# A change to a kernel

A Trainium2 kernel in raw Bass. Each change is traced through the code before it is run; then its result is given, and at the end why.

## The inputs

From the reference program:

~~~python
kernel_name = 'mk_conv_preact_d2_conv_nchw256_r2_a3f990'
~~~

The reference program's inputs, by name, type and shape:

~~~text
x: float32 [4, 128, 96, 96]
L0_conv_qkv_w: float32 [256, 128]
L0_conv_qkv_conv_w: float32 [256, 1, 3, 3]
L0_conv_conv5_w: float32 [128, 1, 3, 3]
L0_conv_conv7_w: float32 [128, 1, 3, 3]
L0_conv_conv9_w: float32 [128, 1, 3, 3]
L0_conv_proj_w: float32 [128, 128]
L0_conv_temperature: float32 [1, 8, 1, 1]
L1_conv_w1: float32 [128, 128, 3, 3]
L1_conv_gamma1: float32 [128]
L1_conv_beta1: float32 [128]
L1_conv_w2: float32 [128, 128, 3, 3]
L1_conv_gamma2: float32 [128]
L1_conv_beta2: float32 [128]
~~~

## The kernel

This version passes the check below. Parts that the changes do not touch are left out, as marked.

~~~python
from contextlib import ExitStack
import numpy as np
import concourse.bass as bass
from concourse import mybir
F32 = mybir.dt.float32
F16 = mybir.dt.float16
BF16 = mybir.dt.bfloat16
ALU = mybir.AluOpType
ACT = mybir.ActivationFunctionType
AX = mybir.AxisListType
ds = bass.ds
NIMG, C, H, W = 4, 128, 96, 96
HW = H * W
HEADS = 8
HD = C // HEADS
GC = 4
NG = C // GC
GPH = HD // GC
SB = 50
S2B = 2 * SB
WP = W + 2
ROWS = 4
CH = ROWS * W
NCH = H // ROWS
# ... lines 25 to 28 left out
MT, MPB, RUN = 7, 3, 4
# ... lines 30 to 32 left out
EDGES = (((0, 0), (SB // RUN, SB % RUN)), (((SB - 2) // RUN, (SB - 2) % RUN), ((S2B - 2) // RUN, (S2B - 2) % RUN)))
PADN = WP * WP
SLAB = NIMG * H // NG
GUARD = 1e-30
KEY_ROOM = 8.0
def constants():
# ... lines 39 to 55 left out
    def parts(a):
        hi = a.astype(np.float16)
# ... lines 58 to 82 left out
    null_cols = np.zeros((2, 2, 2, 2), np.float32)
    for side, first in enumerate((0, SB - 2)):
        rows = [first, first + 1, SB + first, SB + first + 1]
        null_cols[side] = np.linalg.eigh(project[np.ix_(rows, rows)])[1][:, :2].T.reshape(2, 2, 2)
# ... lines 87 to 100 left out
def block_stats_and_projections(nc, d, p):
    with ExitStack() as ctx:
        def sb(name, shape, dt=F32):
            return ctx.enter_context(nc.sbuf_tensor(name, shape, dt))
        def sem(name):
            return ctx.enter_context(nc.semaphore(name))
        QCH = 4
        NPC = NCH // QCH
        NBUF = 3
        NBK = 6
# ... lines 111 to 120 left out
        bias = sb("b1_bias", [C, NIMG, 2])
# ... lines 122 to 134 left out
        psum_k = [ctx.enter_context(nc.psum_tensor(f"b1_pk{i}", [C, 512], F32)) for i in range(NBK)]
# ... lines 136 to 167 left out
        def key_chunk(b, k):
            piece, v, pos = piece_of(k)
            return b * NCH + piece * QCH + pos
        @block.sync
        def _(sp):
# ... lines 173 to 175 left out
            for dst, src in ((wk, d["wk"]), (key_taps, d["key_taps"]), (eye, d["eye"]), (wk_t, d["wk_t"]),
                             (gmean, d["group_mean"]), (wv_t, d["wv_t"])):
                sp.dma_start(dst[:], src).then_inc(s_w, 16)
# ... lines 179 to 181 left out
            for dst, src in ((first, d["first_of_group"]), (p["kraw"], d["key_taps_by_row"]), (p["qraw"], d["query_taps_by_row"]),
                             (p["qpart"], d["map_part"]), (p["kpart"], d["key_part"])):
                sp.dma_start(dst[:], src).then_inc(s_raw, 16)
            for n in range(NIMG * NPC):
                b, piece = n // NPC, n % NPC
# ... lines 187 to 195 left out
        def _(pool):
# ... lines 197 to 210 left out
            for raw, scale, n, reps, high, part, out in (
# ... lines 212 to 214 left out
                wait(G.tensor_tensor(raw_v, raw_v, scale[:].unsqueeze(2).broadcast_to([n, C, reps]), ALU.mult))
                wait(G.tensor_copy(high[:], raw[:]))
                wait(G.tensor_tensor(raw[:], raw[:], high[:], ALU.subtract))
                wait(G.tensor_scalar(high[:], high[:], part[:, 0:1], None, ALU.mult))
                wait(G.tensor_scalar(raw[:], raw[:], part[:, 1:2], None, ALU.mult))
                wait(G.tensor_tensor(out[:], raw[:], high[:], ALU.add))
        @block.vector
        def _(dve):
# ... lines 223 to 241 left out
            dve.sem_inc(s_rows, 1)
            def stats(b, first, last):
# ... lines 244 to 251 left out
                dve.sem_inc(s_mean, 1)
            def deviation(b):
# ... lines 254 to 257 left out
                wait(V.tensor_tensor(col[:, 2:3], col[:, 1:2], mv[:, 1:2], ALU.add))
                dve.sem_inc(s_mean, 1)
            def variance(b):
                dve.wait_ge(s_var, b * 2 + 2)
                V.tensor_scalar(col[:, 3:4], psum_s[:, 0:1], 1e-5, None, ALU.add).then_inc(s_root_in, 1)
            def image_weights(b):
# ... lines 264 to 266 left out
                wait(V.tensor_scalar(col[:, 5:6], col[:, 5:6], -0.5, 1.5, ALU.mult, ALU.add))
# ... lines 268 to 272 left out
                dve.sem_inc(s_wb, 1)
            def image_bias(b):
                dve.wait_ge(s_bsum, b + 1)
                V.tensor_copy(bias[:, b, :], psum_s[:, 0:2]).then_inc(s_bias, 1)
            stats(0, 0, 6)
            dve.wait_ge(s_rsum, 1)
            for k, (n, scale) in enumerate(((KROWS, p["kscale"]), (MROWS, p["qscale"]))):
                wait(V.reciprocal(scale[:], psum_t[0:n, k * C:(k + 1) * C]))
            dve.sem_inc(s_scale, 1)
# ... lines 282 to 287 left out
            for b in range(NIMG):
                for k in range(2 * NCH):
                    piece, v, pos = piece_of(k)
# ... lines 291 to 297 left out
                    V.scalar_tensor_tensor(low, psum_k[g % NBK][:, 0:CH].rearrange("p (r c) -> p r c", c=W),
                                           bias[:, b, 0:1], high, ALU.add, ALU.subtract).then_inc(s_lo, 1)
# ... lines 300 to 310 left out
                    elif n == 1:
                        for j, row in enumerate((p["rstd"], p["nmr"])):
                            wait(V.tensor_tensor(spread[:, j, :, :], row[:].unsqueeze(2).broadcast_to([C, NIMG, NG]),
                                                 first[:].unsqueeze(1).broadcast_to([C, NIMG, NG]), ALU.mult))
                        dve.sem_inc(s_spread, 1)
                    elif n == 10:
                        dve.wait_ge(s_rsum, 2)
                        V.tensor_copy(p["row_stats"][:], psum_t[:, 0:2 * NIMG * NG])
        @block.scalar
        def _(act):
            act.wait_ge(s_zero, 1)
            for b in range(NIMG):
                for row in (0, WP - 1):
                    act.dma_start(d["vpad"][:, b * PADN + row * WP:b * PADN + (row + 1) * WP], zero[:]).then_inc(s_zs, 16)
# ... lines 325 to 329 left out
            for b in range(NIMG):
                act.wait_ge(s_bias, b + 1)
                for k in range(2 * NCH):
                    piece, v, pos = piece_of(k)
# ... lines 334 to 339 left out
                    src = psum_k[g % NBK][:, 0:CH].rearrange("p (r c) -> p r c", c=W)
                    rows = slice(pos * ROWS, (pos + 1) * ROWS)
                    dst = vout[:, n % NBUF, rows, 1:1 + W] if v else khl[:, n % NBUF, rows, 0, 1:1 + W]
                    nc.scalar.activation(dst, src, ACT.Identity, bias=bias[:, b, v:v + 1]).then_inc(s_hi, 1)
                    if v and pos == QCH - 1:
                        act.wait_ge(s_hi, g + 1)
                        at = b * PADN + (WP + piece * QCH * ROWS * WP)
# ... lines 347 to 352 left out
        def _(pe):
            def group_sum(b, which):
                pe.wait_ge(s_mean, b * 2 + which + 1)
                src = mv[:, 0:1] if which == 0 else col[:, 2:3]
                nc.tensor.matmul(psum_s[:, 0:1], gmean[:], src, start=True, stop=True).then_inc(s_var, 1)
# ... lines 358 to 368 left out
            for b in range(NIMG):
                for k in range(2 * NCH):
                    piece, v, pos = piece_of(k)
# ... lines 372 to 377 left out
                    elif k == SPREAD:
                        pe.wait_ge(s_spread, 1)
                        nc.tensor.matmul(psum_t[:, 0:2 * NIMG * NG], ones[:], spread[:].rearrange("p a b g -> p (a b g)"),
# ... lines 381 to 387 left out
                    at = (piece * QCH + pos) * CH
                    nc.tensor.matmul(psum_k[g % NBK][:, 0:CH], w_image[:, b % 2, v, :], x[:, b, at:at + CH],
                                     start=True, stop=True).then_inc(s_mm, 1)
def block_grams(nc, d, p):
    with ExitStack() as ctx:
        def sb(name, shape, dt=F32):
            return ctx.enter_context(nc.sbuf_tensor(name, shape, dt))
        def sem(name):
            return ctx.enter_context(nc.semaphore(name))
        CI = GC * NIMG
        NM = GC * 6
        xraw = sb("b2_xraw", [H, 2, CI * W])
        xh = [sb(f"b2_x{s}", [H, 2, NIMG, GC, W], F16) for s in "hl"]
        kt = sb("b2_kt", [H, 2, CI, 2, WP], F16)
        ya = [sb(f"b2_y{s}", [W, 2, NIMG * 2, SB + 2], F16) for s in "hl"]
        tm = [sb(f"b2_tm{s}", [W, 2, NM, MCOLS], F16) for s in "hl"]
        tk = [sb(f"b2_tk{s}", [H, 2, GC * 3, KCOLS], F16) for s in "hl"]
        rm = sb("b2_rm", [MROWS, 2, NM, MT], F16)
        rk = sb("b2_rk", [KROWS, 2, GC * 3, KT], F16)
        feat = sb("b2_feat", [W, 2, NIMG, S2B // RUN, 4 * HD, RUN], F16)
        edge = sb("b2_edge", [W, 2, 2, NIMG, HD, 2])
        eprod = sb("b2_eprod", [W, 4, 2, NIMG * HD * 2])
        esum = eprod[:, :, 0, :]
        enull = edge[:].rearrange("p a s b e r -> p (a s b e r)")[:, 0:4 * NIMG * HD].rearrange("p (a n) -> p a n", a=4)
        vin = sb("b2_vin", [C, 2, (SLAB + 2) * WP])
        vacc = sb("b2_vacc", [C, 2, SLAB * W])
        vtaps = sb("b2_vtaps", [C, 9])
        gout = sb("b2_gout", [2 * HD * RUN, NIMG, RUN, 4 * HD])
        gcor = sb("b2_gcor", [HD, NIMG * HD])
        ana = sb("b2_ana", [H, 2 * S2B], F16)
        map_place = sb("b2_map_place", [MROWS, NMB * W], F16)
        map_diag = sb("b2_map_diag", [MROWS, MT], F16)
        key_place = sb("b2_key_place", [KROWS, NKB * H], F16)
        key_diag = sb("b2_key_diag", [KROWS, KT], F16)
        null_cols = sb("b2_null", [W, 4, 2, 2])
        NB = 5
        HALF = SLAB // 2
        bank = [ctx.enter_context(nc.psum_tensor(f"b2_bank{i}", [C, 512], F32)) for i in range(NB)]
        gbank = ctx.enter_context(nc.psum_tensor("b2_gram", [C, 512], F32))
        vsum = ctx.enter_context(nc.psum_tensor("b2_value_sum", [C, 2, 512], F32))
        s_c = sem("b2_constants_in")
        s_z = sem("b2_pads_zeroed")
        s_xin = [sem(f"b2_x_rows_in{k}") for k in range(2)]
        s_kin = [sem(f"b2_key_rows_in{k}") for k in range(2)]
        s_vin = [sem(f"b2_value_slab_in{k}") for k in range(2)]
        s_xn = sem("b2_x_normalised")
        s_xh = sem("b2_x_hi")
        s_xl = sem("b2_x_lo")
        s_rm = sem("b2_map_taps_spread")
        s_rk = sem("b2_key_taps_spread")
# ... lines 438 to 444 stand in the diff
        s_edge = sem("b2_edge_null_parts")
        s_gram = sem("b2_gram_summed")
        s_gout = sem("b2_gram_copied")
        s_gst = sem("b2_gram_stored")
        s_carry = sem("b2_wait_carrier")
        NTK = -(-NKB // KPB)
        NTM = -(-NMB // MPB)
        SLOTS = (
            "u kg mq s1 tk",
            "kg s1 mq u tk",
# ... lines 455 to 462 stand in the diff
        row_end = []
        for c, kinds in enumerate(SLOTS):
            for kind in kinds.split():
                if kind == "tk":
                    jobs.append((kind, next(tk_jobs), 0))
                elif kind == "mq":
                    jobs.append((kind, next(mq_jobs), 0))
                else:
                    jobs.append((kind, (c - LAG[kind]) % GC, int(c < LAG[kind])))
            row_end.append(len(jobs) - 1)
        J = len(jobs)
        assert J == 3 * GC + NTM + NTK
        at = {(kind, c): n for n, (kind, c, old) in enumerate(jobs)}
        assert at["u", GC - 1] < at["mq", 0]
        builds = ("tk", "mq")
        LEAD = NTK + NTM
        MID, FIRST, LAST = "mid", "first", "last"
        def active(n, how):
            return not (how == FIRST and jobs[n][2]) and not (how == LAST and jobs[n][0] in builds)
        def count(n, how):
            return sum(active(m, how) for m in range(n + 1))
        def wait_done(eng, i, n, how):
            eng.wait_ge(s_dve, i * J + (count(n, how) + LEAD))
        def level(eng, s):
            done, full = (LEAD + count(J - 1, how) for how in (FIRST, MID))
            eng.wait_ge(s, done)
            eng.sem_inc(s, full - done)
        GPARTS = NIMG // 2 + 1
        GST = 16 * (RUN + 1)
# ... lines 492 to 497 stand in the diff
        block = ctx.enter_context(nc.Block())
        @block.sync
        def _(sp):
            for dst, src in ((ana, d["ana"]), (map_place, d["map_place"]), (key_place, d["key_place"]),
                             (map_diag, d["map_diag"]), (key_diag, d["key_diag"]), (vtaps, d["value_taps"])):
                sp.dma_start(dst[:], src).then_inc(s_c, 16)
            sp.dma_start(null_cols[:].rearrange("p a b c -> p (a b c)"),
                         d["null_cols"].partition_broadcast(W)).then_inc(s_c, 16)
            def load_rows(raw, rows, signal, i, slot):
                for im in range(NIMG):
                    sp.dma_start(raw[:, slot, im * GC * W:(im + 1) * GC * W].rearrange("h (c w) -> h c w", c=GC),
                                 rows[:, im, ds(i * GC, GC), :]).then_inc(signal[slot], 16)
            def load_keys(i, slot):
                for im in range(NIMG):
                    sp.dma_start(kt[:, slot, im * GC:(im + 1) * GC, :, :].rearrange("h c s w -> h c (s w)"),
                                 d["keys_rows"][:, im, ds(i * GC, GC), :]).then_inc(s_kin[slot], 16)
            def load_slab(start, slot):
                sp.dma_start(vin[:, slot, :], d["vpad"][:, ds(start, (SLAB + 2) * WP)]).then_inc(s_vin[slot], 16)
            for i in range(2):
                load_rows(xraw, d["x_rows"], s_xin, i, i)
                load_keys(i, i)
            for i in range(2):
                load_slab(i * SLAB * WP, i)
            def body(k, i, image, ahead):
                slot = k % 2
                if ahead:
                    sp.wait_ge(s_xl, i * NIMG + NIMG)
                    sp.sem_inc(s_carry, 1)
                    load_rows(xraw, d["x_rows"], s_xin, i + 2, slot)
# ... lines 527 to 533 stand in the diff
                    load_slab((i + 2) * (SLAB * WP) + image * (2 * WP), slot)
            def store_gram(head):
                sp.wait_ge(s_gout, head * GPARTS + (GPARTS + 1))
                sp.sem_inc(s_carry, 1)
                for r in range(RUN):
                    rows = slice(r * 2 * HD, (r + 1) * 2 * HD)
                    sp.dma_start(d["gram"][rows, ds(head * (NIMG * 4 * HD), NIMG * 4 * HD)].rearrange("f (b e) -> f b e", b=NIMG),
                                 gout[r::RUN, :, r, :]).then_inc(s_gst, 16)
                sp.dma_start(d["gcor"][:, ds(head * (NIMG * HD), NIMG * HD)], gcor[:]).then_inc(s_gst, 16)
            for i in range(PEEL):
                body(i, i, (i + 2) // (NG // NIMG), True)
            with sp.Fori(0, LOOPS) as hh:
                for k in range(PAIR):
                    if k == GPH:
                        store_gram(hh * 2)
                    body(PEEL + k, hh * PAIR + (PEEL + k), hh + (PEEL + k + 2) // (NG // NIMG), True)
                store_gram(hh * 2 + 1)
            for i in range(NG - GPH, NG):
                body(i, i, (i + 2) // (NG // NIMG), i + 2 < NG)
            store_gram(HEADS - 2)
            store_gram(HEADS - 1)
            for slot in range(2):
                sp.wait_ge(s_xin[slot], NG // 2 * LOAD)
                sp.wait_ge(s_kin[slot], NG // 2 * LOAD)
                sp.wait_ge(s_vin[slot], NG // 2 * 16)
                sp.wait_ge(s_vst[slot], NG // 2 * 16 + 16)
            sp.wait_ge(s_gst, HEADS * GST + GST)
        @block.gpsimd
        def _(pool):
# ... lines 563 to 571 stand in the diff
                                            ALU.subtract).then_inc(s_xl, 1)
            def spread_taps(i, slot):
                for r, diag, parts, n, signal in ((rm, map_diag, p["mparts"], NM, s_rm),
                                                  (rk, key_diag, p["kparts"], GC * 3, s_rk)):
                    rows, _, _, cols = r.shape
# ... lines 577 to 640 stand in the diff
            if kind == "s1":
                return (ya[part][:, c % 2, :, 1:1 + SB], b[0:W, 0:NIMG * S2B].rearrange("p (n w) -> p n w", w=SB))
            if kind in builds:
                return built(kind, c, part, (k + 1) % 2, b)
            g = k - old
            f = (0 if kind == "u" else HD) + part * 2 * HD + (g % GPH) * GC + c
            return (feat[:, (g // GPH) % 2, :, :, f, :].rearrange("h b n r -> h (b n) r"),
                    b[0:W, 0:NIMG * S2B].rearrange("h (m r) -> h m r", r=RUN))
        def built(kind, j, part, slot, b):
            wide, per, total, dst, n = {"mq": (MT, MPB, NMB, tm, NM), "tk": (KT, KPB, NKB, tk, GC * 3)}[kind]
            nb = min(per, total - j * per)
            return (dst[part][:, slot, :, j * per * wide:(j * per + nb) * wide].rearrange("p m (b o) -> p b m o", o=wide),
                    b[0:W, 0:nb * n * wide].rearrange("p (b m o) -> p b m o", b=nb, m=n))
        units = [[(2 * e + im, blk) for im in range(2) for blk in range(S2B // RUN)] for e in range(GPARTS - 1)]
        PER = 10
        START, COPY_AT, NULL_AT = [0, 6], [5, 11, 14], 12
        def chunk(k, n):
            return k % GPH * GC + sum(n > end for end in row_end) - 1
        lead = [("tk", j) for j in range(NTK)] + [("mq", j) for j in range(NTM)]
        @block.scalar
# ... lines 661 to 684 stand in the diff
                act.wait_ge(s_gram, head * GPARTS + (e + 1 + GPARTS))
                if e < GPARTS - 1:
                    ins = nc.scalar.copy(gout[:, 2 * e:2 * e + 2, :, :].rearrange("p b r f -> p b f r"),
                                         gbank[:].rearrange("p (b f r) -> p b f r", b=2, r=RUN))
                else:
                    ins = nc.scalar.copy(gcor[:], gbank[0:HD, 0:NIMG * HD])
# ... lines 691 to 702 stand in the diff
                    nc.scalar.copy(*target(n, 0, k)).then_inc(s_hi, 1)
# ... lines 704 to 711 stand in the diff
            body(0, 0, 0, FIRST)
            level(act, s_hi)
            for i in range(1, PEEL):
                body(i, i, 0, MID)
            with act.Fori(0, LOOPS) as hh:
                for k in range(PAIR):
                    body(PEEL + k, hh * PAIR + (PEEL + k), hh * (PAIR // 2), MID, hh * 2 + k // GPH)
            for i in range(NG - GPH, NG):
                body(i, i, 0, LAST if i + 1 == NG else MID, HEADS - 2)
            act.wait_ge(s_pe, TAIL + 1)
            nc.scalar.copy(*target(at["u", GC - 1], 0, NG)).then_inc(s_hi, 1)
            for e in range(GPARTS):
                copy_gram(HEADS - 1, e)
        @block.vector
        def _(dve):
            for k in range(2):
                dve.sem_inc(s_vst[k], 16)
# ... lines 729 to 746 stand in the diff
                high, _ = target(n, 0, k)
                nc.vector.tensor_tensor(out, src, high, ALU.subtract).then_inc(s_dve, 1)
            def body(k, i, pairs, how):
                m = 0
                for n in range(J):
                    if active(n, how):
# ... lines 753 to 761 stand in the diff
                nc.vector.tensor_tensor(out, src, high, ALU.subtract).then_inc(s_dve, 1)
            body(0, 0, 0, FIRST)
            level(dve, s_dve)
            for i in range(1, PEEL):
                body(i, i, 0, MID)
            with dve.Fori(0, LOOPS) as hh:
                for k in range(PAIR):
                    body(PEEL + k, hh * PAIR + (PEEL + k), hh * (PAIR // 2), MID)
            for i in range(NG - GPH, NG):
                body(i, i, 0, LAST if i + 1 == NG else MID)
            dve.wait_ge(s_hi, TAIL + 1)
            low(at["u", GC - 1], NG)
        @block.tensor
        def _(pe):
            pe.wait_ge(s_c, 7 * 16)
            def three(out, w_hi, w_lo, m_hi, m_lo, first, last):
                nc.tensor.matmul(out, w_hi, m_hi, start=first, stop=False)
                nc.tensor.matmul(out, w_hi, m_lo, start=False, stop=False)
                return nc.tensor.matmul(out, w_lo, m_hi, start=False, stop=last)
            def build(kind, j, b, slot):
                wide, per, total, n, place, r = {"mq": (MT, MPB, NMB, NM, map_place, rm),
                                                 "tk": (KT, KPB, NKB, GC * 3, key_place, rk)}[kind]
                for m in range(min(per, total - j * per)):
                    blk = j * per + m
                    ins = nc.tensor.matmul(b[0:W, m * n * wide:(m + 1) * n * wide], place[:, blk * W:(blk + 1) * W],
                                           r[:, slot, :, :].rearrange("p n o -> p (n o)"), start=True, stop=True)
                ins.then_inc(s_pe, 1)
            def run(n, k):
# ... lines 790 to 793 left out
                if kind == "s1":
                    for im in range(NIMG):
                        ins = three(b[0:W, im * S2B:(im + 1) * S2B], xh[0][:, slot, im, c, :], xh[1][:, slot, im, c, :],
                                    ana[:, 0:S2B], ana[:, S2B:], True, True)
                elif kind == "kg":
                    for im in range(NIMG):
                        for dj in range(3):
                            keys = [kt[:, slot, im * GC + c, q, dj:dj + W] for q in range(2)]
                            taps = [t[:, slot, c * 3 + dj, 0:S2B] for t in tk]
                            ins = three(b[0:W, im * S2B:(im + 1) * S2B], keys[0], keys[1], taps[0], taps[1],
                                        dj == 0, dj == 2)
                elif kind == "u":
# ... lines 806 to 813 left out
                ins.then_inc(s_pe, 1)
            def gram_part(head, parity, e, first, last):
                if first == 0:
                    pe.wait_ge(s_gout, head * GPARTS + (e + 1))
                for n, (im, blk) in list(enumerate(units[e]))[first:last]:
                    half = im % 2 * (4 * HD * RUN)
                    f = feat[:, parity, im, blk, :, :].rearrange("w f r -> w (f r)")
                    ins = nc.tensor.matmul(gbank[:, half:half + 4 * HD * RUN], f[:, 0:2 * HD * RUN], f,
                                           start=(blk == 0), stop=(blk == S2B // RUN - 1))
                    if n == len(units[e]) - 1:
                        ins.then_inc(s_gram, 1)
            def gram_null(head):
                pe.wait_ge(s_edge, head + 1)
                pe.wait_ge(s_gout, head * GPARTS + GPARTS)
                for im in range(NIMG):
                    for a in range(4):
                        f = enull[:, a, im * HD:(im + 1) * HD]
                        ins = nc.tensor.matmul(gbank[0:HD, im * HD:(im + 1) * HD], f, f, start=(a == 0), stop=(a == 3))
                ins.then_inc(s_gram, 1)
            before = {"u": "s1"}
            def body(k, i, pairs, how, gram=None):
                reached = [-J]
                def need(m):
                    if m > reached[0] and not (how == FIRST and (m < 0 or jobs[m][2])):
                        reached[0] = m
                        if m >= 0:
                            wait_done(pe, i, m, how)
                        else:
                            wait_done(pe, i - 1, m % J, MID)
                for n, (kind, c, old) in enumerate(jobs):
                    if active(n, how):
                        m = n - NB if n >= NB else max(m for m in range(J) if m % NB == n % NB) - J
                        while m >= 0 and not active(m, how):
                            m = m - NB if m >= NB else max(q for q in range(J) if q % NB == n % NB) - J
                        need(m)
                        if kind == "s1" and c == 0:
                            pe.wait_ge(s_xl, i * NIMG + NIMG)
                        if kind == "kg" and c == 0:
                            pe.wait_ge(s_kin[k % 2], pairs * LOAD + (k // 2 + 1) * LOAD)
                            need(at["tk", NTK - 1] - J)
                        if kind == "u" and not old and c == 0:
                            need(at["mq", NTM - 1] - J)
                        if kind in before:
                            m = at[before[kind], c]
                            need(m - J * (old - jobs[m][2]))
                        if kind in builds:
                            if c == 0:
                                pe.wait_ge(s_rk if kind == "tk" else s_rm, i + 2)
                            build(kind, c, bank[n % NB], (k + 1) % 2)
                        else:
                            run(n, k)
                    if gram is not None and n in row_end:
                        piece, parity = chunk(k, n), (k // GPH - 1) % 2
                        if piece == 0:
                            need(at["u", GC - 1])
                        for e, first in enumerate(START):
                            if first <= piece and (piece - first) * PER < len(units[e]):
                                gram_part(gram, parity, e, (piece - first) * PER, (piece - first + 1) * PER)
                        if piece == NULL_AT:
                            gram_null(gram)
            pe.sem_inc(s_gram, GPARTS)
# ... lines 875 to 880 left out
            pe.wait_ge(s_dve, LEAD)
            body(0, 0, 0, FIRST)
            pe.wait_ge(s_dve, LEAD + count(J - 1, FIRST))
# ... lines 884 to 897 left out
def block_attention(nc, d, p):
    with ExitStack() as ctx:
        def sb(name, shape, dt=F32):
            return ctx.enter_context(nc.sbuf_tensor(name, shape, dt))
        def sem(name):
            return ctx.enter_context(nc.semaphore(name))
# ... lines 904 to 916 left out
        scale = sb("b3_scale", [HD, 2, HEADS])
# ... lines 918 to 940 left out
        def _(sp):
# ... lines 942 to 950 left out
            for dst, src in small:
                sp.dma_start(dst, src).then_inc(s_in, 16)
            for dst, src in large:
                sp.dma_start(dst, src).then_inc(s_win, 16)
# ... lines 955 to 961 left out
        def _(dve):
# ... lines 963 to 984 left out
            dve.sem_inc(s_ga, 1)
# ... lines 986 to 997 left out
            dve.sem_inc(s_go, 1)
# ... lines 999 to 1007 left out
            dve.sem_inc(s_ga, 1)
# ... lines 1009 to 1012 left out
            dve.sem_inc(s_go, 1)
# ... lines 1014 to 1029 left out
        def _(pe):
# ... lines 1031 to 1046 left out
            pe.wait_ge(s_att, 16 * HEADS)
# ... lines 1048 to 1050 left out
def block_convolutions(nc, d, p):
    with ExitStack() as ctx:
        def sb(name, shape, dt=F32):
            return ctx.enter_context(nc.sbuf_tensor(name, shape, dt))
        def sem(name):
            return ctx.enter_context(nc.semaphore(name))
# ... lines 1057 to 1061 left out
        NPC = 8
# ... lines 1063 to 1078 left out
        RC = VSLOTS * VP
        RND = NCH // RC
        NBK = 3
# ... lines 1082 to 1105 left out
        s_carry = sem("b4_wait_carrier")
# ... lines 1107 to 1120 left out
        def _(sp):
# ... lines 1122 to 1126 left out
            with sp.Fori(1, NIMG * RND) as r:
                for k in range(VSLOTS):
                    sp.wait_ge(s_pm, r * RC + (k + 1 - VSLOTS) * VP)
                    sp.sem_inc(s_carry, 1)
# ... lines 1131 to 1137 left out
        def _(pool):
            nc.gpsimd.memset(sg[:], 0.0).then_inc(s_z, 1)
            def load_x(b):
                with pool.Fori(0, RND) as r:
                    piece = ds(r * (RC * CH), RC * CH)
                    pool.dma_start(xs[:, b % 2, piece], d["x_c"][:, b, piece]).then_inc(s_x[b - 1], 16)
                    pool.wait_ge(s_x[b - 1], r * 16 + 16)
                    pool.sem_inc(s_carry, 1)
            load_x(1)
            for b in range(2):
                with pool.Fori(0, RND) as r:
                    pool.wait_ge(s_x1, r * RC + (b * NCH + RC + NBK))
                    pool.sem_inc(s_carry, 1)
                    piece = ds(r * (RC * CH), RC * CH)
                    pool.dma_start(d["x1"][:, b, piece], xs[:, b, piece]).then_inc(s_xst, 16)
                    pool.wait_ge(s_xst, r * 16 + (b * RND * 16 + 16))
                    pool.sem_inc(s_carry, 1)
# ... lines 1155 to 1158 left out
            for b, q in list(early) + late:
                if (b, q) in late:
                    pool.wait_ge(s_out[pieces.index((b + 2, q))], 16)
                pool.dma_start(x1_of(b, q), d["x1"][:, b, q * FQ:(q + 1) * FQ]).then_inc(s_back[b * NPC + q], 16)
        @block.scalar
        def _(act):
            act.wait_ge(s_z, 1)
            def root(n, dst, src):
                act.wait_ge(s_sq, n)
                nc.scalar.activation(dst, src, ACT.Sqrt).then_inc(s_sqd, 1)
# ... lines 1169 to 1178 left out
            def copy(nth, k, r=None):
                b = nth % NIMG
                if r is None:
                    act.wait_ge(s_cm, nth * NCH + k + 1)
                    dst = y[:, b, k * CH:(k + 1) * CH]
                else:
                    act.wait_ge(s_cm, r * RC + (nth * NCH + k + 1))
                    dst = y[:, b, ds(r * (RC * CH) + k * CH, CH)]
                nc.scalar.copy(dst, cbank[k % NBK][:, 0:CH]).then_inc(s_y, 1)
# ... lines 1188 to 1190 left out
            for b in range(NIMG):
# ... lines 1192 to 1194 left out
                last = NCH - RC
# ... lines 1196 to 1229 left out
            for n, (b, q) in enumerate(pieces):
                if n >= NT:
                    act.wait_ge(s_fo, n + 1 - NT)
                nc.scalar.activation(t_of[n % NT], y[:, b, q * FQ:(q + 1) * FQ], ACT.Identity,
                                     scale=ab[:, 1, 0:1], bias=cb[:, b:b + 1]).then_inc(s_t, 1)
        @block.vector
        def _(dve):
# ... lines 1237 to 1242 left out
            def inverse_root(n, v, r, t):
                dve.sem_inc(s_sq, 1)
# ... lines 1245 to 1250 left out
            def add_x(b, r, k):
                dve.wait_ge(s_pm, r * RC + (b * NCH + k + 1))
                xc = xs[:, b % 2, ds(r * (RC * CH) + k * CH, CH)]
                V.tensor_tensor(xc, pbank[k % NBK][:, 0:CH], xc, ALU.add).then_inc(s_x1, 1)
            def x1_stats(b, r, k):
                dve.wait_ge(s_x1, r * RC + (b * NCH + k + 1 + NBK))
                V.bn_stats(bn[:, ds(r * RC + k, 1), :].rearrange("p o s -> p (o s)"),
                           xs[:, b % 2, ds(r * (RC * CH) + k * CH, CH)]).then_inc(s_bn, 1)
            def y_stats(nth, r, k):
                b = nth % NIMG
                dve.wait_ge(s_y, r * RC + (nth * NCH + k + 1 + NBK))
                V.bn_stats(bny[:, ds(r * RC + (b * NCH + k), 1), :].rearrange("p o s -> p (o s)"),
                           y[:, b, ds(r * (RC * CH) + k * CH, CH)]).then_inc(s_bn, 1)
            def aggregate(b):
                dve.wait_ge(s_bn, X1_STATS[b])
                step(V.bn_aggr(mv[:, b, :], bn[:].rearrange("p a b -> p (a b)")))
                dve.sem_inc(s_gsum, 1)
            def center(b):
                dve.wait_ge(s_grp, b + 1)
                step(V.tensor_scalar(neg_mean[:, b:b + 1], psum_g[0][:, b:b + 1], -1.0, None, ALU.mult))
                dve.sem_inc(s_ready, 1)
# ... lines 1272 to 1286 left out
            dve.sem_inc(s_x1, NBK)
            dve.sem_inc(s_y, NBK)
# ... lines 1289 to 1314 left out
            dve.sem_inc(s_gsum, 1)
# ... lines 1316 to 1320 left out
            dve.sem_inc(s_ready, 1)
# ... lines 1322 to 1333 left out
            dve.sem_inc(s_ready, 1)
            for n, (b, q) in enumerate(pieces):
# ... lines 1336 to 1338 left out
                V.scalar_tensor_tensor(x1_of(b, q), x1_of(b, q), r1[:, b:b + 1], t_of[n % NT],
                                       ALU.mult, ALU.add).then_inc(s_fo, 1)
# ... lines 1341 to 1390 left out
def build(nc, a, out):
# ... lines 1392 to 1404 left out
    with ExitStack() as ctx:
        def sb(name, shape, dt=F32):
            return ctx.enter_context(nc.sbuf_tensor(name, shape, dt))
        p = {n: sb(n, shape) for n, shape in (("rstd", [C, NIMG]), ("nmr", [C, NIMG]), ("alpha", [C, 2]),
                                              ("gamma", [C, 2]), ("beta", [C, 2]))}
        with ExitStack() as two:
            p["row_stats"] = two.enter_context(nc.sbuf_tensor("row_stats", [C, 2 * NIMG * NG], F32))
# ... lines 1412 to 1462 left out
~~~

## The check

Each version is built for the chip and then run in the instruction-level simulator with its race detector on. The run must end, and the outputs must be finite and agree with the reference within bounds. A version can fail by a data race, a semaphore race, a deadlock, NaN or inf, wrong values, a read of memory that it has not written, or a refusal by the build. The simulator fills memory that was never written with NaN and refuses most reads of bytes that still belong to an earlier tile.

## Change 1, to the kernel above

~~~diff
--- before.py
+++ after.py
@@ -438,7 +438,8 @@
         s_pe = sem("b2_job_summed")
         s_hi = sem("b2_job_hi_copied")
         s_dve = sem("b2_job_split")
-        s_tap0 = sem("b2_value_first_tap")
+        s_prod = sem("b2_value_tap_product")
+        s_padd = sem("b2_value_product_added")
         s_tap = sem("b2_value_tap_added")
         s_vst = [sem(f"b2_value_slab_stored{k}") for k in range(2)]
         s_estep = sem("b2_edge_step")
@@ -455,8 +456,10 @@
             "kg s1 mq u tk",
             "kg s1 mq u mq",
         )
-        NO_TAP = (2, 7, 12, 17)
-        NORMALISE, HIGH_X, FIRST_TAP = 4, 12, 1
+        NO_TAP = (2, 4, 6, 8, 12, 14, 16, 18)
+        TAPS = 6
+        NORMALISE, HIGH_X = (4, 6, 7, 8), (13, 14)
+        FIRST_TAP, PRODUCTS = (1, 11), (2, 5, 12, 15)
         LAG = {"s1": 0, "kg": 0, "u": 1}
         tk_jobs, mq_jobs = iter(range(NTK)), iter(range(NTM))
         jobs = []
@@ -492,6 +495,8 @@
         LOAD = 16 * NIMG
         PAIR = 2 * GPH
         PEEL = GPH
+        def vhalf(slot, half):
+            return vacc[:, slot % 2, half * HALF * W:(half + 1) * HALF * W]
         LOOPS = (NG - 2 * GPH) // PAIR
         assert PEEL + LOOPS * PAIR + GPH == NG
         TAIL = LEAD + (NG - 1) * J + count(J - 1, LAST)
@@ -527,7 +532,7 @@
                     sp.wait_ge(s_pe, i * J + (count(at["kg", GC - 1], FIRST if k == 0 else MID) + LEAD))
                     sp.sem_inc(s_carry, 1)
                     load_keys(i + 2, slot)
-                sp.wait_ge(s_tap, i * 16 + 16)
+                sp.wait_ge(s_tap, i * (2 * TAPS) + 2 * TAPS)
                 sp.sem_inc(s_carry, 1)
                 sp.dma_start(d["values"][:, ds(i * (SLAB * W), SLAB * W)], vacc[:, slot, :]).then_inc(s_vst[slot], 16)
                 if ahead:
@@ -563,9 +568,9 @@
             for t in ya:
                 nc.gpsimd.memset(t[:], 0.0).then_inc(s_z, 1)
             pool.wait_ge(s_z, 2)
-            def low_x(i, slot):
-                pool.wait_ge(s_xh, i + 1)
-                for im in range(NIMG):
+            def low_x(i, slot, part):
+                pool.wait_ge(s_xh, i * 2 + (part + 1))
+                for im in range(2 * part, 2 * part + 2):
                     nc.gpsimd.tensor_tensor(xh[1][:, slot, im, :, :].rearrange("h c w -> h (c w)"),
                                             xraw[:, slot, im * GC * W:(im + 1) * GC * W],
                                             xh[0][:, slot, im, :, :].rearrange("h c w -> h (c w)"),
@@ -577,64 +582,88 @@
                     nc.gpsimd.tensor_tensor(r[:, slot, :, :], parts[:, ds(i * n, n)].unsqueeze(2).broadcast_to([rows, n, cols]),
                                             diag[:].unsqueeze(1).broadcast_to([rows, n, cols]), ALU.mult).then_inc(signal, 1)
             ESTEPS = 4 + 4 + 2
-            def null_parts(head, parity):
-                base = head * ESTEPS
-                for side in range(2):
-                    for s in range(2):
-                        blk, r = EDGES[side][s]
-                        hi, lo = (feat[:, parity, :, blk, q * 2 * HD:q * 2 * HD + HD, r:r + 2] for q in range(2))
-                        nc.gpsimd.tensor_tensor(edge[:, side, s, :, :, :], hi, lo, ALU.add).then_inc(s_estep, 1)
-                pool.wait_ge(s_estep, base + 4)
-                pool.sem_inc(s_carry, 1)
-                for side in range(2):
-                    for j in range(2):
-                        nc.gpsimd.tensor_tensor(
-                            eprod[:, side * 2 + j, :, :].rearrange("p s (n r) -> p s n r", r=2),
-                            edge[:, side, :, :, :, :].rearrange("p s b e r -> p s (b e) r"),
-                            null_cols[:, side * 2 + j, :, :].unsqueeze(2).broadcast_to([W, 2, NIMG * HD, 2]),
-                            ALU.mult).then_inc(s_estep, 1)
-                pool.wait_ge(s_estep, base + 8)
+            def null_sums(head, parity, side):
+                for s in range(2):
+                    blk, r = EDGES[side][s]
+                    hi, lo = (feat[:, parity, :, blk, q * 2 * HD:q * 2 * HD + HD, r:r + 2] for q in range(2))
+                    nc.gpsimd.tensor_tensor(edge[:, side, s, :, :, :], hi, lo, ALU.add).then_inc(s_estep, 1)
+            def null_products(head, side):
+                if side == 0:
+                    pool.wait_ge(s_estep, head * ESTEPS + 4)
+                    pool.sem_inc(s_carry, 1)
+                for j in range(2):
+                    nc.gpsimd.tensor_tensor(
+                        eprod[:, side * 2 + j, :, :].rearrange("p s (n r) -> p s n r", r=2),
+                        edge[:, side, :, :, :, :].rearrange("p s b e r -> p s (b e) r"),
+                        null_cols[:, side * 2 + j, :, :].unsqueeze(2).broadcast_to([W, 2, NIMG * HD, 2]),
+                        ALU.mult).then_inc(s_estep, 1)
+            def null_adds(head):
+                pool.wait_ge(s_estep, head * ESTEPS + 8)
                 pool.sem_inc(s_carry, 1)
                 for side in range(2):
                     nc.gpsimd.tensor_tensor(esum[:, side * 2:side * 2 + 2, :], esum[:, side * 2:side * 2 + 2, :],
                                             eprod[:, side * 2:side * 2 + 2, 1, :], ALU.add).then_inc(s_estep, 1)
-                pool.wait_ge(s_estep, base + ESTEPS)
+            def null_ends(head):
+                pool.wait_ge(s_estep, head * ESTEPS + ESTEPS)
                 pool.sem_inc(s_carry, 1)
                 ends = esum.rearrange("p a (n r) -> p a n r", r=2)
                 nc.gpsimd.tensor_tensor(enull, ends[:, :, :, 0], ends[:, :, :, 1], ALU.add).then_inc(s_edge, 1)
-            def body(k, i, how):
+            def edges(head, parity, i, j, part):
+                if j == 0:
+                    if part == 0:
+                        wait_done(pool, i, at["u", GC - 1], MID)
+                        pool.sem_inc(s_carry, 1)
+                        pool.wait_ge(s_gram, head * GPARTS + GPARTS)
+                        pool.sem_inc(s_carry, 1)
+                    null_sums(head, parity, part)
+                elif j == 1:
+                    null_products(head, part)
+                elif j == 2:
+                    if part == 0:
+                        null_adds(head)
+                    else:
+                        null_ends(head)
+            def add_product(i, slot, half, n):
+                pool.wait_ge(s_prod, i * 4 + (2 * half + n + 1))
+                pool.sem_inc(s_carry, 1)
+                whole, room = vhalf(slot, half), vhalf(slot - half, 1 - half)
+                nc.gpsimd.tensor_tensor(whole, whole, room, ALU.add).then_inc(s_padd, 1)
+            def body(k, i, how, head=None):
+                if how != LAST and not (isinstance(i, int) and i + 2 >= NG):
+                    pool.wait_ge(s_pe, i * J + LEAD)
+                    pool.sem_inc(s_carry, 1)
+                    spread_taps(i + 2, k % 2)
+                for n in range(2):
+                    add_product(i, k % 2, 1, n)
+                    if head is not None:
+                        edges(head, (k // GPH - 1) % 2, i, k % GPH, n)
                 if how != LAST:
-                    if not (isinstance(i, int) and i + 2 >= NG):
-                        pool.wait_ge(s_pe, i * J + LEAD)
-                        pool.sem_inc(s_carry, 1)
-                        spread_taps(i + 2, k % 2)
-                    low_x(i + 1, (k + 1) % 2)
-            def edges(head, parity, i):
-                wait_done(pool, i, at["u", GC - 1], MID)
-                pool.sem_inc(s_carry, 1)
-                pool.wait_ge(s_gram, head * GPARTS + GPARTS)
-                pool.sem_inc(s_carry, 1)
-                null_parts(head, parity)
+                    for n in range(2):
+                        add_product(i + 1, (k + 1) % 2, 0, n)
+                        low_x(i + 1, (k + 1) % 2, n)
             pool.wait_ge(s_c, 7 * 16)
             spread_taps(0, 0)
-            low_x(0, 0)
+            for part in range(2):
+                low_x(0, 0, part)
             spread_taps(1, 1)
+            for n in range(2):
+                add_product(0, 0, 0, n)
             for i in range(PEEL):
                 body(i, i, MID)
             with pool.Fori(0, LOOPS) as hh:
                 for k in range(PAIR):
-                    i = hh * PAIR + (PEEL + k)
-                    body(PEEL + k, i, MID)
-                    if k % GPH == 0:
-                        edges(hh * 2 + k // GPH, k // GPH, i)
+                    body(PEEL + k, hh * PAIR + (PEEL + k), MID, hh * 2 + k // GPH)
             for i in range(NG - GPH, NG):
-                body(i, i, LAST if i + 1 == NG else MID)
-                if i == NG - GPH:
-                    edges(HEADS - 2, (HEADS - 2) % 2, i)
+                body(i, i, LAST if i + 1 == NG else MID, HEADS - 2)
             pool.wait_ge(s_dve, TAIL + 1)
             pool.wait_ge(s_gram, (HEADS - 1) * GPARTS + GPARTS)
             pool.sem_inc(s_carry, 1)
-            null_parts(HEADS - 1, (HEADS - 1) % 2)
+            for side in range(2):
+                null_sums(HEADS - 1, (HEADS - 1) % 2, side)
+            for side in range(2):
+                null_products(HEADS - 1, side)
+            null_adds(HEADS - 1)
+            null_ends(HEADS - 1)
         def target(n, part, k):
             kind, c, old = jobs[n]
             b = bank[n % NB]
@@ -661,24 +690,31 @@
         def _(act):
             act.wait_ge(s_z, 2)
             act.wait_ge(s_c, 7 * 16)
-            def normalise(i, slot, loads):
-                act.wait_ge(s_xin[slot], loads * LOAD)
-                for im in range(NIMG):
-                    piece = xraw[:, slot, im * GC * W:(im + 1) * GC * W]
-                    last = nc.scalar.activation(piece, piece, ACT.Identity,
-                                                bias=p["row_stats"][0:H, ds(i + (NIMG * NG + im * NG), 1)],
-                                                scale=p["row_stats"][0:H, ds(i + im * NG, 1)])
-                last.then_inc(s_xn, 1)
-            def high_x(i, slot):
-                act.wait_ge(s_xn, i + 1)
-                nc.scalar.copy(xh[0][:, slot, :, :, :].rearrange("h b c w -> h (b c w)"), xraw[:, slot, :]).then_inc(s_xh, 1)
-            def first_tap(k, loads):
-                slot = k % 2
-                act.wait_ge(s_vin[slot], loads * 16)
-                act.wait_ge(s_vst[slot], loads * 16)
-                nc.scalar.activation(vacc[:, slot, :].rearrange("p (r c) -> p r c", c=W),
-                                     vin[:, slot, :].rearrange("p (r c) -> p r c", c=WP)[:, 0:SLAB, 0:W],
-                                     ACT.Copy, scale=vtaps[:, 0:1]).then_inc(s_tap0, 1)
+            def normalise(i, slot, loads, im):
+                if im == 0:
+                    act.wait_ge(s_xin[slot], loads * LOAD)
+                piece = xraw[:, slot, im * GC * W:(im + 1) * GC * W]
+                nc.scalar.activation(piece, piece, ACT.Identity,
+                                     bias=p["row_stats"][0:H, ds(i + (NIMG * NG + im * NG), 1)],
+                                     scale=p["row_stats"][0:H, ds(i + im * NG, 1)]).then_inc(s_xn, 1)
+            def high_x(i, slot, part):
+                act.wait_ge(s_xn, i * NIMG + (2 * part + 2))
+                nc.scalar.copy(xh[0][:, slot, 2 * part:2 * part + 2, :, :].rearrange("h b c w -> h (b c w)"),
+                               xraw[:, slot, 2 * part * GC * W:(2 * part + 2) * GC * W]).then_inc(s_xh, 1)
+            def product(out, slot, half, t):
+                src = vin[:, slot, :].rearrange("p (r c) -> p r c", c=WP)[:, half * HALF:(half + 1) * HALF, t:t + W]
+                return nc.scalar.activation(out.rearrange("p (r c) -> p r c", c=W), src, ACT.Copy, scale=vtaps[:, t:t + 1])
+            def first_tap(slot, half, loads):
+                if half == 0:
+                    act.wait_ge(s_vin[slot], loads * 16)
+                    act.wait_ge(s_vst[slot], loads * 16)
+                product(vhalf(slot, half), slot, half, 0)
+            def tap_product(i, slot, half, t, started):
+                if t == 2:
+                    act.wait_ge(s_padd, i * 4 + (2 * half + 1))
+                elif started:
+                    act.wait_ge(s_tap, (i * 2 + half) * TAPS + (1 - TAPS))
+                product(vhalf(slot - half, 1 - half), slot, half, t).then_inc(s_prod, 1)
             def copy_gram(head, e):
                 if e == 0:
                     act.wait_ge(s_gst, head * GST + GST)
@@ -691,12 +727,17 @@
                 ins.then_inc(s_gout, 1)
             def body(k, i, pairs, how, gram=None):
                 for n, (kind, c, old) in enumerate(jobs):
-                    if n == NORMALISE and how != LAST:
-                        normalise(i + 1, (k + 1) % 2, pairs + ((k + 1) // 2 + 1))
-                    if n == HIGH_X and how != LAST:
-                        high_x(i + 1, (k + 1) % 2)
-                    if n == FIRST_TAP:
-                        first_tap(k, pairs + (k // 2 + 1))
+                    if n in NORMALISE and how != LAST:
+                        normalise(i + 1, (k + 1) % 2, pairs + ((k + 1) // 2 + 1), NORMALISE.index(n))
+                    if n in HIGH_X and how != LAST:
+                        high_x(i + 1, (k + 1) % 2, HIGH_X.index(n))
+                    for half, of, slot in ((1, i, k % 2), (0, i + 1, (k + 1) % 2)):
+                        if how == LAST and half == 0:
+                            continue
+                        if n == FIRST_TAP[1 - half]:
+                            first_tap(slot, half, pairs + ((k + 1) // 2 + 1))
+                        if n in PRODUCTS[2 - 2 * half:4 - 2 * half]:
+                            tap_product(of, slot, half, 1 + PRODUCTS.index(n) % 2, True)
                     if not active(n, how):
                         continue
                     act.wait_ge(s_pe, i * J + (count(n, how) + LEAD))
@@ -704,8 +745,13 @@
                     if gram is not None and n - 1 in [-1] + row_end and chunk(k, n) in COPY_AT:
                         copy_gram(gram, COPY_AT.index(chunk(k, n)))
             act.sem_inc(s_gout, 1)
-            normalise(0, 0, 1)
-            high_x(0, 0)
+            for im in range(NIMG):
+                normalise(0, 0, 1, im)
+            for part in range(2):
+                high_x(0, 0, part)
+            first_tap(0, 0, 1)
+            for t in (1, 2):
+                tap_product(0, 0, 0, t, False)
             for m, (kind, j) in enumerate(lead):
                 act.wait_ge(s_pe, m + 1)
                 nc.scalar.copy(*built(kind, j, 0, 0, bank[m % NB])).then_inc(s_hi, 1)
@@ -729,18 +775,20 @@
             dve.sem_inc(s_gst, GST)
             dve.wait_ge(s_z, 2)
             dve.wait_ge(s_c, 7 * 16)
-            def tap(k, i, m):
-                slot, half, t = k % 2, m // 8, m % 8 + 1
+            def tap(k, i, m, last):
+                slot, half, t = k % 2, m // TAPS, m % TAPS + 3
                 src = vin[:, slot, :].rearrange("p (r c) -> p r c", c=WP)[:, half * HALF + t // 3:(half + 1) * HALF + t // 3,
                                                                           t % 3:t % 3 + W]
                 src = src.rearrange("p (b r) c -> p b r c", b=2)
                 whole = vacc[:, slot, half * HALF * W:(half + 1) * HALF * W].rearrange("p (b r c) -> p b r c", b=2, c=W)
                 part = vsum[:, :, 0:HALF // 2 * W].rearrange("p b (r c) -> p b r c", c=W)
-                if m == 0:
-                    dve.wait_ge(s_tap0, i + 1)
+                if t == 3:
+                    dve.wait_ge(s_padd, i * 4 + (2 * half + 2))
+                if t == 8 and not last:
+                    dve.wait_ge(s_padd, i * 4 + (2 * half + 4))
                 if m or not isinstance(i, int) or i:
-                    dve.wait_ge(s_tap, i * 16 + m)
-                nc.vector.scalar_tensor_tensor(whole if t == 8 else part, src, vtaps[:, t:t + 1], whole if t == 1 else part,
+                    dve.wait_ge(s_tap, i * (2 * TAPS) + m)
+                nc.vector.scalar_tensor_tensor(whole if t == 8 else part, src, vtaps[:, t:t + 1], whole if t == 3 else part,
                                                ALU.mult, ALU.add).then_inc(s_tap, 1)
             def low(n, k):
                 out, src = target(n, 1, k)
@@ -753,9 +801,9 @@
                         dve.wait_ge(s_hi, i * J + (count(n, how) + LEAD))
                         low(n, k)
                     if n not in NO_TAP:
-                        tap(k, i, m)
+                        tap(k, i, m, how == LAST and m == 2 * TAPS - 1)
                         m += 1
-                assert m == 16, m
+                assert m == 2 * TAPS, m
             for m, (kind, j) in enumerate(lead):
                 dve.wait_ge(s_hi, m + 1)
                 (out, src), (high, _) = (built(kind, j, part, 0, bank[m % NB]) for part in (1, 0))
~~~

### Trace

1. Hunks in order.
- Semaphores: `s_tap0` goes; `s_prod` and `s_padd` arrive.
- Schedule: `NO_TAP` has 8 entries, `TAPS = 6`, with new positions for `NORMALISE`, `HIGH_X`, `FIRST_TAP`, `PRODUCTS`.
- `vhalf(slot, half)`: a half of `vacc`, [C, HALF*W].
- SP: the store waits for 12 taps per slab instead of 16.
- Pool: `low_x` in two parts; `null_parts` split into four pieces; `edges` spread over four bodies; new `add_product` reads and writes `vacc`.
- ACT: `normalise` and `high_x` split; `first_tap` per half; `tap_product` writes a "room" in `vacc`.
- DVE: `tap` does t = 3..8 per half, with waits on `s_padd`.

2. Counts. The old schedule had 16 taps and 4 `NO_TAP` entries, so J = 20. Now 20 - 8 = 12 taps, at n = 0, 1, 3, 5, 7, 9 for half 0 and 10, 11, 13, 15, 17, 19 for half 1. That meets `assert m == 2 * TAPS`. The store's `i * 12 + 12` agrees.

3. `normalise` and `high_x`. `s_xn` gets 4 per row group; `high_x` part 0 waits `i*4+2`, part 1 `i*4+4`. Part 0 copies images 0 and 1, which are the first two increments on the in-order ACT queue. `s_xh` gets 2 per group and `low_x` waits `i*2+part+1`. These agree. `s_xl` still gets 4 per group.

4. Null parts. `ESTEPS` = 10: sums 2+2, products 2+2, adds 2. Products wait for base+4, adds for base+8, ends for base+10. Both `null_sums` come in the body with j = 0 and both products in the next, so each count is reachable. `edges` with j = 3 does nothing. `edge` is rewritten by `enull` only after the products. The row-group cadence leaves `feat` readers in a later body than before. Does a later `u` overwrite that parity? Sums stay in the j = 0 body, where the old call stood, so the reads move little. No new fault is apparent here.

5. Room addresses, as the code has them. ACT writes `vhalf(slot - half, 1 - half)` and Pool's `room` uses the same expression.
- Half 1 of slab i: room = `vhalf(slot-1, 0)`, the half 0 of the *other* slot, which holds slab i-1.
- Half 0 of slab i: room = `vhalf(slot, 1)`, the slab's own half 1.
The waits seem aimed elsewhere: half 1's t = 1 product waits `s_tap >= 12i+1`, the tap by which DVE has read slab i's own half 0 into `vsum`. DVE's t = 8 write of half 0 waits `s_padd >= 4i+4`, the end of half 1's products. Those protect slab i's own half 0 as room for half 1. Likewise half 0 of slab i+1 waits `12i+7`, the tap that has read slab i's half 1. So the waits guard the opposite slot from the one addressed. Whether other lines protect the addressed bytes is the next question.

6. First trip. ACT's prologue: `first_tap(0, 0, 1)` writes `vhalf(0,0)`; `tap_product(0,0,0,1,False)` writes room `vhalf(0,1)` and `s_prod` becomes 1. Pool adds, `s_padd` = 1. The t = 2 product waits `s_padd >= 1`, writes `vhalf(0,1)` again, `s_prod` = 2. Pool's second `add_product(0,0,0,1)` now reads `vhalf(0,1)`, giving `s_padd` = 2.
   ACT goes on with the lead copies, then `body(0, 0, 0, FIRST)`. At n = 0 the job is an old "u" and inactive. At n = 1, `n == FIRST_TAP[0]`, `first_tap(0, 1, 1)` writes `vhalf(0,1)`. With half = 1 it has no wait at all.

7. Does an indirect chain put Pool's second read before that write? The lead copies wait on `s_pe` for lead builds, which depend on `s_rm`/`s_rk` from `spread_taps`. Pool issues those before `add_product(0, 0, 0, n)`, so they say nothing about the adds. DVE's first tap does wait for `s_padd >= 2`, but that tap sits in DVE's body 0, and ACT's first `s_pe` wait of body 0 comes only after `first_tap` at n = 1. No `s_padd >= 2` wait or derived one stands between. Pool's read of `vhalf(0,1)` and ACT's write of the same bytes are therefore unordered. The overview page of the Trainium skill says engines run in parallel and synchronise only through semaphores.

8. Steady state, i = 1. Body 1 at n = 2 runs `tap_product(1, 1, 1, 1, True)`, waiting `s_tap >= 13` and writing `vhalf(0, 0)`. SP's store of slab 0 waits `s_tap >= 12`, then a DMA reads `vacc[:, 0, :]`, both halves. Its completion goes to `s_vst[0]`. Has ACT waited on that? Its only `s_vst` waits lie in `first_tap` with half 0: in body 0 at n = 11 for slot 1, count 16 (supplied by DVE's `sem_inc`), and in body 1 at n = 11 for slot 0, which is after n = 2. DVE's tap 13 does not wait for the store either. The write can overlap the DMA's read of finished values, a second race, recurring for every i >= 1.

9. A middle trip has the same pattern: at body i, n = 2, slab i-1's half 0 is overwritten while its store is guarded only at n = 11. In the last group, i = NG-1, half 1 products still write the other slot's half 0, with slab NG-2's store possibly in flight. The early bodies have already met the fault.

10. Could the waits deadlock first? DVE's t = 8 of half 0 at n = 9 needs `s_padd >= 4i+4`; ACT's half 1 products are at n = 2 and 5 and need taps of n = 0 and Pool's adds, all available earlier. The t = 8 of half 1 at n = 19 needs `4i+6`; ACT's n = 12 and 15 products need tap 12i+7 at n = 10. For the last tap `last` drops the wait. Pool's order, half 1 adds then half 0 adds, follows `s_prod`. No cycle shows in the printed lines.

11. Operand legality: ACT copies with a [P,1] scale from `vtaps` to SBUF, as before, and Pool's adds are SBUF only. `s_prod` counts, `i*4 + 2*half + n + 1`, match production order. No space growth: no tensors are added, and the Trainium skill's PSUM bar on GpSimd is not touched.

12. Weighing: the room expression names the wrong slot for both halves. The unordered pair met earliest is Pool's second add reading `vhalf(0,1)` against ACT's unguarded `first_tap` of half 1 in body 0; the store of slab 0 against ACT's product in body 1 follows. Both involve bytes with no ordering semaphore, so the race detector is forecast to report a data race before values are compared. Wrong values are the alternative if it does not.

Verdict before the run: it fails with a data race (chance of passing: 4 in 100).

### Result

The version failed with a data race.

~~~text
RaceCondition: Single-core race (core 0)
WRITE(b2_vacc) without proper synchronization with prior op READ(b2_vacc) which is Pool instruction #39, but this WRITE is only synchronized with Pool instructions through #38.
Prior Instruction I-2387 :  PL TensorTensor out=[dt.float32@b2_vacc_set:[[2304, 128], [1, 576]]] in=[dt.float32@b2_vacc_set:[[2304, 128], [1, 576]], dt.float32@b2_vacc_set+576:[[2304, 128], [1, 576]]] op=AluOpType.add  update:S[b2_value_product_added]++1
Current Instruction I-3158 : ACT Activation out=[dt.float32@b2_vacc_set+576:[[2304, 128], [1, 576]]] in=[dt.float32@b2_vin_set+588:[[2744, 128], [98, 6], [1, 96]], 0, dt.float32@b2_vtaps_set:[[9, 128], [1, 1]], 0] func=ActivationFunctionType.Copy 
~~~

## Trying a fix

Steps 5 to 7 found it. Pool #39, I-2387, is the prologue's second add, reading its room at `b2_vacc` offset 576; I-3158 is `first_tap(0, 1, 1)` writing there. Both room expressions must name the half that the `s_tap` and `s_padd` waits guard, which also cures step 8.

~~~diff
--- before.py
+++ after.py
@@ -627,5 +627,5 @@
                 pool.wait_ge(s_prod, i * 4 + (2 * half + n + 1))
                 pool.sem_inc(s_carry, 1)
-                whole, room = vhalf(slot, half), vhalf(slot - half, 1 - half)
+                whole, room = vhalf(slot, half), vhalf(slot + half - 1, 1 - half)
                 nc.gpsimd.tensor_tensor(whole, whole, room, ALU.add).then_inc(s_padd, 1)
             def body(k, i, how, head=None):
@@ -715,5 +715,5 @@
                 elif started:
                     act.wait_ge(s_tap, (i * 2 + half) * TAPS + (1 - TAPS))
-                product(vhalf(slot - half, 1 - half), slot, half, t).then_inc(s_prod, 1)
+                product(vhalf(slot + half - 1, 1 - half), slot, half, t).then_inc(s_prod, 1)
             def copy_gram(head, e):
                 if e == 0:
~~~

Half 1 now borrows its own slab's half 0 between taps 12i+1 and 12i+6; half 0 of slab i+1 borrows slab i's half 1 between taps 12i+7 and 12i+12. The prologue borrows slot 1's half 1, whose first write follows an ACT wait for `s_padd >= 5`. Stores wait for the closing tap. No count or allocation changes. The remaining risk is another fault of the large change, in the null parts or split normalisation, hidden so far. Chance of passing: 87 in 100.

The patched version passed the check.

The run confirms the repair: the reported race is gone and no further fault shows. It cures the fault and gives up nothing of the change; the patched version was not run on a chip. The two edits were tested together only. The forecast's "whose first write follows" is false: the prologue's own product writes `vhalf(1, 1)` first, and the next first tap there follows the wait.

## Why change 1 failed

The rule is that a write, of scratch or of a result, must be ordered after every earlier read of the bytes that it overwrites; the overview page of the Trainium skill calls unsynchronised concurrent access to the same memory a real hazard. Before the change Pool never touched `vacc`, and `first_tap` wrote a whole slab once, behind its `s_vst` wait. A chip can be harmed: Pool could add half 1's first tap to half 0 (not run).

The trace in hindsight. The trace's forecast was right, and steps 5 to 7 decided it. Step 7's lead chain rests partly on left-out PE lines; the message settles it.

Step 1, "`edges` spread over four bodies": it is called in four, but its work falls in three, since only j = 0, 1, 2 act.

Step 4, "leaves `feat` readers in a later body than before": Pool's only `feat` reads are in `null_sums`, still in the j = 0 body.

Step 8's list of "only `s_vst` waits" omits the prologue's `first_tap(0, 0, 1)`; its finding stands by the code, though the message does not show it. That second fault is absent from the patched version, whose half 1 room is its own slab's half 0, before that slab's store.

To carry over. When a change borrows part of a double buffer as scratch, evaluate the slot expression for each half and check that the waits guard those very bytes, including against an unguarded write such as this `first_tap` of half 1 in the first body.
